# A change to a kernel

A Trainium2 kernel in raw Bass. Each change is traced through the code before it is run; then its result is given, and at the end why.

## The inputs

From the reference program:

~~~python
kernel_name = 'mk_prb_d1_jaxref_r4_7d77a6'
~~~

The reference program's inputs, by name, type and shape:

~~~text
L0_attn_queries: float32 [4, 1024, 256]
L0_attn_Wq: float32 [256, 1024]
L0_attn_Wkv: float32 [256, 2048]
L0_attn_Wout: float32 [1024, 256]
L0_attn_bout: float32 [256]
L0_ffn_w_gate: float32 [704, 256]
L0_ffn_w_up: float32 [704, 256]
L0_ffn_w_down: float32 [256, 704]
~~~

## The kernel

This version passes the check below. Parts that the changes do not touch are left out, as marked.

~~~python
from contextlib import ExitStack
import numpy as np
import concourse.bass as bass
from concourse import mybir
F32 = mybir.dt.float32
F32R = mybir.dt.float32r
I32 = mybir.dt.int32
ALU = mybir.AluOpType
ACT = mybir.ActivationFunctionType
AX = mybir.AxisListType
P = 128
BATCH, SEQ, D = 4, 1024, 256
HEADS, DH, ROT = 16, 64, 32
INNER = HEADS * DH
FF = 704
BLOCK16 = 16
TOK = BATCH * SEQ
TILES = TOK // P
DC = D // P
FT = -(-FF // P)
FPAD = FT * P
FH = FF // 2
PAIRS = INNER // P
STEPS = BATCH * PAIRS
QT = SEQ // P
WP = 3 * P
GRP = 4
GCOL = GRP * P
SCALE = DH ** -0.5
EPS = 1e-5
EXPONENT = 0x7F800000
ROUND_AT = 1.5 * 2.0 ** 22
TIE_DOWN = 1.0 + 2.0 ** -21
HI, LO = 0, 1
PARTS = ((HI, HI), (LO, HI), (HI, LO))
class Chain:
    def __init__(self, eng, sem):
        self.eng, self.sem, self.base, self.n = eng, sem, 0, 0
    def turn(self, base):
        self.base, self.n = base, 0
    def mark(self, ins):
        ins.then_inc(self.sem, 1)
        self.n += 1
    def wait(self):
        self.eng.wait_ge(self.sem, self.base + self.n)
    def link(self, ins, beside=None):
        self.mark(ins)
        if beside:
            beside()
        self.wait()
def blocks(ap):
    return ap.rearrange("p (n c) -> p n c", c=BLOCK16)
def spread(ap):
    return ap.unsqueeze(2).to_broadcast([P, ap.shape[1], BLOCK16])
def scale_steps(v, src, tmp):
    nb = src.shape[1] // BLOCK16
    amax, scale, inv = (a[:, 0:nb] for a in tmp[0:3])
# ... lines 58 to 63 left out
def block_scales(nc, chain, src, tmp, beside=()):
    for k, step in enumerate(scale_steps(nc.vector, src, tmp)):
        chain.link(step(), beside[k] if k < len(beside) else None)
def round_steps(v, m_v, src, dst, tmp):
    cols = src.shape[1]
    scale, inv = (a[:, 0:cols // BLOCK16] for a in tmp[1:3])
    y, m = (a[:, 0:cols] for a in tmp[3:5])
    return [
        lambda: v.tensor_tensor(blocks(y), blocks(src), spread(inv), ALU.mult),
        lambda: m_v.tensor_scalar(m.bitcast(I32), y.bitcast(I32), EXPONENT, None, ALU.bitwise_and),
        lambda: m_v.tensor_scalar(m, m, 1.0, ROUND_AT, ALU.max, ALU.mult),
        lambda: v.tensor_tensor(y, y, m, ALU.add),
        lambda: v.tensor_tensor(y, y, m, ALU.subtract),
        lambda: v.tensor_tensor(blocks(dst), blocks(y), spread(scale), ALU.mult),
    ]
def round_blocks(nc, chain, src, dst, tmp, beside=()):
    *steps, last = round_steps(nc.vector, nc.vector, src, dst, tmp)
    for k, step in enumerate(steps):
        chain.link(step(), beside[k] if k < len(beside) else None)
    return last()
SCALE_OPS = 4
X_OPS = SCALE_OPS + 2
H_OPS = SCALE_OPS + 3
def weights_part(nc, sb, psum, sem, io, kept):
# ... lines 88 to 94 left out
    scale = sb("scale", [P, FT * D // BLOCK16], F32)
# ... lines 96 to 103 left out
    tables_in, w_ff_in, x_in, wp_loaded = sem("tables_in"), [sem(f"w_ff_in{i}") for i in range(3)], sem("x_in"), [sem(f"wp_loaded{i}") for i in range(2)]
    pads, chain_s, quantised = sem("pads"), sem("w_chain"), sem("w_quantised")
# ... lines 106 to 109 left out
    wgT, wdT, x_all, mean, rstd = kept["wgT"], kept["wdT"], kept["x_all"], kept["mean"], kept["rstd"]
# ... lines 111 to 119 left out
    with nc.Block() as block:
        @block.sync
        def _(sp):
            full = FF // P
            for w, name in enumerate(("w_gate", "w_up")):
                rows = w_in[:, w, :].rearrange("p (t k) -> p t k", k=D)
                sp.dma_start(rows[:, 0:full, :],
                             io[name][0:full * P, :].rearrange("(t p) k -> p t k", p=P)).then_inc(w_ff_in[w], 16)
                sp.dma_start(rows[0:FF - full * P, full, :], io[name][full * P:FF, :]).then_inc(w_ff_in[w], 16)
            sp.dma_start(wd_in[:, :].rearrange("p (o k) -> p o k", o=DC)[:, :, 0:FF],
                         io["w_down"].rearrange("(o p) k -> p o k", p=P)).then_inc(w_ff_in[2], 16)
            sp.dma_start(ident[:, :], io["tables"][:, 0:P]).then_inc(tables_in, 16)
            sp.dma_start(x_all[:, :].rearrange("p (t d) -> p t d", d=D),
                         io["x"].rearrange("(t p) d -> p t d", p=P)).then_inc(x_in, 16)
            sp.dma_start(kept["bout"][:, :].rearrange("p (t d) -> p t d", d=D)[:, 0, :],
                         io["bout"].partition_broadcast(P)).then_inc(tables_in, 16)
            sp.dma_start(wo_in[:, :].rearrange("p (c n) -> p c n", c=PAIRS),
                         io["Wout"].rearrange("(c p) n -> p c n", p=P)).then_inc(wo_loaded, 16)
            for pr in range(PAIRS):
                u = pr % 2
                if pr >= 2:
                    sp.wait_ge(wp_low, pr - 1)
                sp.dma_start(wp_in[:, u, :], io["w_pairs"][pr]).then_inc(wp_loaded[u], 16)
                if pr >= 1:
                    sp.wait_ge(wp_low, pr)
                    sp.dma_start(io["wp_scratch"][pr - 1], wp_hl[:, 1 - u, :, :].bitcast(F32)).then_inc(wp_stored[1 - u], 16)
            sp.wait_ge(wp_low, PAIRS)
            sp.dma_start(io["wp_scratch"][PAIRS - 1], wp_hl[:, 1, :, :].bitcast(F32)).then_inc(wp_stored[1], 16)
            for u in range(2):
                sp.wait_ge(wp_stored[u], 16 * PAIRS // 2)
            sp.wait_ge(tables_in, 32)
        @block.gpsimd
        def _(pool):
            used, full = FF % P, FF // P
            nc.gpsimd.memset(w_in[used:P, :, full * D:FT * D], 0.0).then_inc(pads, 1)
            pool.wait_ge(pads, 1)
            nc.gpsimd.memset(wd_in[:, :].rearrange("p (o k) -> p o k", o=DC)[:, :, FF:FPAD], 0.0).then_inc(pads, 1)
            for pr in range(PAIRS):
                u = pr % 2
                pool.wait_ge(wp_high, pr + 1)
                nc.gpsimd.tensor_tensor(wp_hl[:, u, LO, :], wp_in[:, u, :], wp_hl[:, u, HI, :].bitcast(F32),
                                        ALU.subtract).then_inc(wp_low, 1)
            pool.wait_ge(wo_high, 1)
            nc.gpsimd.tensor_tensor(wo[:, LO, :], wo_in[:, :], wo[:, HI, :].bitcast(F32), ALU.subtract)
        @block.vector
        def _(dve):
            chain = Chain(dve, chain_s)
            def low_parts(n):
                dve.wait_ge(high_out, n + 1)
                for src, dst in outputs(n, *units[n]):
                    last = nc.vector.tensor_tensor(dst[LO], src, dst[HI].bitcast(F32), ALU.subtract)
                last.then_inc(low_out, 1)
            def statistics(k):
                if k == 0:
                    dve.wait_ge(x_in, 16)
                for t in range(GRP * k, GRP * (k + 1)):
                    nc.vector.bn_stats(stats[:, t, :], x_all[:, t * D:(t + 1) * D]).then_inc(stats_done, 1)
            dve.wait_ge(pads, 2)
            beside = [lambda k=k: statistics(k) for k in range(TILES // GRP)]
            for w in range(2):
                dve.wait_ge(w_ff_in[w], 32)
                block_scales(nc, chain, w_in[:, w, :], tmp)
                round_blocks(nc, chain, w_in[:, w, :], wq8[:, w, :], tmp).then_inc(quantised, 1)
                if w == 1:
                    low_parts(0)
                    low_parts(1)
            dve.wait_ge(w_ff_in[2], 16)
            block_scales(nc, chain, wd_in[:, :], tmp, beside[0:4])
            low_parts(2)
            low_parts(3)
            round_blocks(nc, chain, wd_in[:, :], wd8[:, :], tmp, beside[4:8]).then_inc(quantised, 1)
            dve.wait_ge(tables_in, 32)
            for t in range(1, GRP):
                nc.vector.tensor_copy(kept["bout"][:, t * D:(t + 1) * D], kept["bout"][:, 0:D])
            dve.wait_ge(stats_done, TILES)
            v = nc.vector
            even, odd = stats[:, :, 1], stats[:, :, 4]
            total, diff, spread, var, root = (a[:, :] for a in ln)
            chain.link(v.tensor_tensor(total, even, odd, ALU.add))
            chain.link(v.tensor_scalar(mean[:, :], total, 0.5, None, ALU.mult))
            chain.link(v.tensor_tensor(diff, even, odd, ALU.subtract))
            chain.link(v.tensor_tensor(spread, stats[:, :, 2], stats[:, :, 5], ALU.add))
            chain.link(v.scalar_tensor_tensor(out=diff, in0=diff, scalar=0.25, in1=diff, op0=ALU.mult, op1=ALU.mult))
            chain.link(v.scalar_tensor_tensor(out=var, in0=spread, scalar=1.0 / D, in1=diff, op0=ALU.mult, op1=ALU.add))
            v.tensor_scalar(var, var, EPS, None, ALU.add).then_inc(var_ready, 1)
            dve.wait_ge(sd_ready, 1)
            chain.link(v.reciprocal(root, root))
            chain.link(v.tensor_tensor(total, root, root, ALU.mult))
            chain.link(v.scalar_tensor_tensor(out=total, in0=total, scalar=-0.5, in1=var, op0=ALU.mult, op1=ALU.mult))
            chain.link(v.scalar_tensor_tensor(out=rstd[:, :], in0=total, scalar=1.5, in1=root, op0=ALU.add, op1=ALU.mult))
            for n in range(4, len(units)):
                low_parts(n)
        @block.scalar
        def _(act):
            def high_parts(n):
                act.wait_ge(turned, n + 1)
                for src, dst in outputs(n, *units[n]):
                    last = nc.scalar.activation(dst[HI], src, ACT.Copy)
                last.then_inc(high_out, 1)
            def high_pair(pr):
                u = pr % 2
                act.wait_ge(wp_loaded[u], 16 * (pr // 2 + 1))
                if pr >= 2:
                    act.wait_ge(wp_stored[u], 16 * (pr // 2))
                nc.scalar.activation(wp_hl[:, u, HI, :], wp_in[:, u, :], ACT.Copy).then_inc(wp_high, 1)
            for pairs, tiles in (((0, 1), (0, 1)), ((2, 3), (2, 3)), ((4, 5, 6, 7), ())):
                for pr in pairs:
                    high_pair(pr)
                for n in tiles:
                    high_parts(n)
            act.wait_ge(wo_loaded, 16)
            nc.scalar.activation(wo[:, HI, :], wo_in[:, :], ACT.Copy).then_inc(wo_high, 1)
            for n in range(4, len(units)):
                high_parts(n)
            act.wait_ge(var_ready, 1)
            nc.scalar.activation(ln[4][:, :], ln[3][:, :], ACT.Sqrt).then_inc(sd_ready, 1)
        @block.tensor
        def _(pe):
            pe.wait_ge(tables_in, 32)
            for n, (kind, w, c) in enumerate(units):
                pe.wait_ge(quantised, w + 1 if kind == "gu" else 3)
                if n >= 2:
                    pe.wait_ge(low_out, n - 1)
                dst = ps[n % 2]
                if kind == "gu":
                    for t in range(FT):
                        last = nc.tensor.transpose(dst[:, t * P:(t + 1) * P],
                                                   wq8[:, w, t * D + c * P:t * D + (c + 1) * P], ident[:, :])
                else:
                    for j in range(c, min(c + 4, FT)):
                        for o in range(DC):
                            at = (j - c) * D + o * P
                            last = nc.tensor.transpose(dst[:, at:at + P],
                                                       wd8[:, o * FPAD + j * P:o * FPAD + (j + 1) * P], ident[:, :])
                last.then_inc(turned, 1)
def ffn_part(nc, sb, psum, sem, io, kept):
    NG = TILES // GRP
    xn = sb("xn", [P, 2, GRP * D], F32)
# ... lines 258 to 263 left out
    xnT = sb("xnT", [P, GRP, 2, DC, P], F32R)
    xqT = sb("xqT", [P, GRP, 2, DC, P], F32R)
    sg = sb("sg", [P, FF], F32)
    h = sb("h", [P, FF], F32)
    hq = sb("hq", [P, FPAD], F32)
    hT = sb("hT", [P, 2, FT, P], F32R)
    xb = sb("xb", [P, 2, GRP * D], F32)
    res = sb("res", [P, 2, D], F32)
    turn = psum("turn", [P, 2 * 512], F32)
    x_ps = psum("x_ps", [P, 512], F32)
    gate_ps = psum("gate_ps", [P, 2, 512], F32)
    up_ps = psum("up_ps", [P, 2, 512], F32)
    down_ps = psum("down_ps", [P, 512], F32)
    chain_s, pool_chain = sem("f_chain"), sem("f_pool_chain")
    h_summed, h_rounded = sem("h_summed"), sem("h_rounded")
    pad_zero, first_ready = sem("pad_zero"), sem("first_ready")
    x_normed, x_steps, y_ready, group_ready = sem("x_normed"), sem("x_steps"), sem("y_ready"), sem("group_ready")
    x_turned, x_high, x_low = sem("x_turned"), sem("x_high"), sem("x_low")
    xn_stored = sem("xn_stored")
    bias_added = sem("bias_added")
    gate_up, silu_done, h_done, hq_ready = sem("gate_up"), sem("silu_done"), sem("h_done"), sem("hq_ready")
    h_turned, h_high, h_low, down_done = sem("h_turned"), sem("h_high"), sem("h_low"), sem("down_done")
    res_ready, res_stored = sem("res_ready"), [sem(f"res_stored{i}") for i in range(2)]
    x_all, mean, rstd, ident = kept["x_all"], kept["mean"], kept["rstd"], kept["ident"]
    wgT, wdT = kept["wgT"], kept["wdT"]
    def groups(eng, group):
        group(0, 0)
        group(1, 1)
        with eng.Fori(1, NG // 2 - 1) as n:
            group(n * 2, 0)
            group(n * 2 + 1, 1)
        group(NG - 2, 0)
        group(NG - 1, 1)
    def ahead(g, k):
        return type(g) is not int or g + k < NG
    def h_tmp(t):
        return tmp[0], scales[:, t % 2, :], *tmp[2:]
    def x_parts(t):
        for to, c0 in ((xnT, 0), (xqT, 2 * P)):
            yield to[:, t], x_ps[:, c0:c0 + 2 * P].rearrange("p (c n) -> p c n", c=DC)
    with nc.Block() as block:
        @block.vector
        def _(dve):
            chain = Chain(dve, chain_s)
            def x_step(g, u, k):
                if k == 0:
                    dve.wait_ge(x_normed, g)
                else:
                    dve.wait_ge(x_steps, X_OPS * (g - 1) + k)
                if k == SCALE_OPS:
                    dve.wait_ge(y_ready, g)
                steps = (scale_steps(nc.vector, xn[:, u, :], xtmp)
                         + round_steps(nc.gpsimd, nc.vector, xn[:, u, :], xq[:, u, :], xtmp)[1:3])
                steps[k]().then_inc(x_steps, 1)
            def normalise(g, u, t):
                if t == 0:
                    if not (type(g) is int and g < 2):
                        dve.wait_ge(x_turned, GRP * (g - 1))
                        dve.wait_ge(group_ready, g - 1)
                at = g * GRP + t
                ins = nc.vector.tensor_scalar(
                    xn[:, u, t * D:(t + 1) * D], x_all[:, bass.ds(at * D, D)], mean[:, bass.ds(at, 1)],
                    rstd[:, bass.ds(at, 1)], ALU.subtract, ALU.mult)
                if t == GRP - 1 and not (type(g) is int and g == 0):
                    ins.then_inc(x_normed, 1)
                return ins
            def low_x(n, t, i):
                if i == 0:
                    dve.wait_ge(x_high, n + 1)
                to, src = list(x_parts(t))[i]
                ins = nc.vector.tensor_tensor(to[:, LO], src, to[:, HI].bitcast(F32), ALU.subtract)
                if i == 1:
                    ins.then_inc(x_low, 1)
            def low_h(n):
                dve.wait_ge(h_high, n + 1)
                nc.vector.tensor_tensor(hT[:, LO, :, :], turn[:, 0:FPAD].rearrange("p (c n) -> p c n", c=FT),
                                        hT[:, HI, :, :].bitcast(F32), ALU.subtract).then_inc(h_low, 1)
            def add_rest(g, u, t):
                dve.wait_ge(down_done, g * GRP + t + 1)
                dve.wait_ge(bias_added, g + 1)
                if not (type(g) is int and g * GRP + t < 2):
                    dve.wait_ge(res_stored[t % 2], 16 * (g * 2 + t // 2))
                nc.vector.tensor_tensor(res[:, t % 2, :], down_ps[:, 0:D], xb[:, u, t * D:(t + 1) * D],
                                        ALU.add).then_inc(res_ready, 1)
            def group(g, u):
                chain.turn(first_ops + g * GRP * H_OPS)
                for t in range(GRP):
                    n = g * GRP + t
                    early = type(n) is int and n < 2
                    later = []
                    if t == 0 and ahead(g, 2):
                        for tile in range(GRP):
                            normalise(g + 2, u, tile)
                        later = [lambda k=k: x_step(g + 2, u, k) for k in range(SCALE_OPS)]
                    if t == 2 and ahead(g, 2):
                        later = [lambda k=k: x_step(g + 2, u, k) for k in range(SCALE_OPS, X_OPS)]
                    dve.wait_ge(silu_done, n + 1)
                    nc.vector.tensor_tensor(h[:, :].rearrange("p (a n) -> p a n", a=2),
                                            sg[:, :].rearrange("p (a n) -> p a n", a=2),
                                            up_ps[:, :, 0:FH], ALU.mult).then_inc(h_done, 1)
                    dve.wait_ge(h_done, n + 1)
                    block_scales(nc, chain, h[:, :], h_tmp(t), later)
                    if not early:
                        low_h(n - 2)
                    if not (type(n) is int and n == 0):
                        dve.wait_ge(hq_ready, n)
                    scaled, masked, bounded, summed, _, _ = round_steps(nc.vector, nc.vector, h[:, :], hq[:, 0:FF], h_tmp(t))
                    for step in (scaled, masked, bounded):
                        chain.link(step())
                    summed().then_inc(h_summed, 1)
                    if ahead(g, 1):
                        for i in range(2):
                            low_x(n + GRP, t, i)
                    if t >= 2:
                        add_rest(g, u, t - 2)
                    elif not early:
                        add_rest(g - 1, 1 - u, GRP + t - 2)
            nc.vector.memset(hq[:, FF:FPAD], 0.0).then_inc(pad_zero, 1)
            for t in range(GRP):
                chain.mark(normalise(0, 0, t))
            chain.wait()
            block_scales(nc, chain, xn[:, 0, :], tmp)
            round_blocks(nc, chain, xn[:, 0, :], xq[:, 0, :], tmp).then_inc(first_ready, 1)
            first_ops = chain.n
            for t in range(GRP):
# ... lines 389 to 391 left out
            for t in range(GRP):
                for i in range(2):
                    low_x(t, t, i)
            groups(dve, group)
            for t in (GRP - 2, GRP - 1):
                low_h(TILES - GRP + t)
                add_rest(NG - 1, 1, t)
        @block.gpsimd
        def _(pool):
            chain = Chain(pool, pool_chain)
            def x_steps_of(g, u):
                scaled, _, _, added, rounded, last = round_steps(nc.gpsimd, nc.vector, xn[:, u, :], xq[:, u, :], xtmp)
                def scale():
                    pool.wait_ge(x_steps, X_OPS * (g - 1) + SCALE_OPS)
                    scaled().then_inc(y_ready, 1)
                def add_and_subtract():
                    chain.turn((g - 1) * 2)
                    pool.wait_ge(x_steps, X_OPS * g)
                    chain.link(added())
                    chain.link(rounded())
                return scale, add_and_subtract, lambda: last().then_inc(group_ready, 1)
            def round_h(n, t):
                *_, rounded, last = round_steps(nc.gpsimd, nc.vector, h[:, :], hq[:, 0:FF], h_tmp(t))
                pool.wait_ge(h_summed, n + 1)
                rounded().then_inc(h_rounded, 1)
                if not (type(n) is int and n == 0):
                    pool.wait_ge(h_turned, n)
                pool.wait_ge(h_rounded, n + 1)
                last().then_inc(hq_ready, 1)
            def bias(g, u):
                nc.gpsimd.tensor_tensor(xb[:, u, :], x_all[:, bass.ds(g * GRP * D, GRP * D)], kept["bout"][:, :],
                                        ALU.add).then_inc(bias_added, 1)
            def group(g, u):
                x_work = x_steps_of(g + 2, u) if ahead(g, 2) else (None,) * 3
                for t in range(GRP):
                    if t == GRP - 1 and ahead(g, 1) and not (type(g) is int and g == 0):
                        pool.wait_ge(res_ready, g * GRP)
                    if t and x_work[t - 1]:
                        x_work[t - 1]()
                    if t == GRP - 1 and ahead(g, 1):
                        bias(g + 1, 1 - u)
                    round_h(g * GRP + t, t)
            for work in x_steps_of(1, 1):
                work()
            bias(0, 0)
            groups(pool, group)
        @block.scalar
        def _(act):
            def high_x(n, t):
                act.wait_ge(x_turned, n + 1)
                if t == 0 and not (type(n) is int and n == 0):
                    act.wait_ge(xn_stored, 4 * n)
                for to, src in x_parts(t):
                    ins = nc.scalar.activation(to[:, HI], src, ACT.Copy)
                ins.then_inc(x_high, 1)
            def high_h(n):
                act.wait_ge(h_turned, n + 1)
                if not (type(n) is int and n == 0):
                    act.wait_ge(down_done, n)
                nc.scalar.activation(hT[:, HI, :, :], turn[:, 0:FPAD].rearrange("p (c n) -> p c n", c=FT),
                                     ACT.Copy).then_inc(h_high, 1)
            def silu(n):
                act.wait_ge(gate_up, n + 1)
                if not (type(n) is int and n == 0):
                    act.wait_ge(h_done, n)
                nc.scalar.activation(sg[:, :].rearrange("p (a n) -> p a n", a=2), gate_ps[:, :, 0:FH],
                                     ACT.Silu).then_inc(silu_done, 1)
            def group(g, u):
                for t in range(GRP):
                    n = g * GRP + t
                    if t + 1 < GRP or ahead(g, 1):
                        silu(n + 1)
                    if ahead(g, 1):
                        high_x(n + GRP, t)
                    if not (type(n) is int and n == 0):
                        high_h(n - 1)
            for t in range(GRP):
                high_x(t, t)
            silu(0)
            groups(act, group)
            high_h(TILES - 1)
        @block.tensor
        def _(pe):
            def turn_x(n, u, t):
                if not (type(n) is int and n == 0):
                    pe.wait_ge(x_low, n)
                for i, src in enumerate((xn, xq)):
                    for c in range(DC):
                        ins = nc.tensor.transpose(x_ps[:, (DC * i + c) * P:(DC * i + c + 1) * P],
                                                  src[:, u, t * D + c * P:t * D + (c + 1) * P], ident[:, :])
                ins.then_inc(x_turned, 1)
            def gate_and_up(n, t):
                pe.wait_ge(x_low, n + 1)
                for w, ps in enumerate((gate_ps, up_ps)):
                    if not (type(n) is int and n == 0):
                        pe.wait_ge(h_done if w else silu_done, n)
                    for a in range(2):
                        k = 0
# ... lines 490 to 501 left out
            def down(n):
                pe.wait_ge(h_low, n + 1)
                if not (type(n) is int and n == 0):
                    pe.wait_ge(res_ready, n)
                k = 0
                for hs, ws in PARTS:
                    for j in range(FT):
                        ins = nc.tensor.matmul(down_ps[:, 0:D], hT[:, hs, j, :], wdT[:, ws, j * D:(j + 1) * D],
                                               start=k == 0, stop=k == 3 * FT - 1)
                        k += 1
                ins.then_inc(down_done, 1)
            def group(g, u):
                for t in range(GRP):
                    n = g * GRP + t
                    if t + 1 < GRP or ahead(g, 1):
                        gate_and_up(n + 1, (t + 1) % GRP)
                    if ahead(g, 1):
                        if t == 0:
                            pe.wait_ge(group_ready, g + 1)
                        turn_x(n + GRP, 1 - u, t)
                    if not (type(n) is int and n < 2):
                        down(n - 2)
                    if not (type(n) is int and n == 0):
                        turn_h(n - 1)
# ... lines 526 to 535 left out
        def _(sp):
            def store_x(g):
                sp.wait_ge(x_low, (g + 1) * GRP)
                sp.dma_start(io["xn_scratch"][bass.ds(g * GRP, GRP)].rearrange("t p n -> p t n"),
                             xnT[:, :, :, :, :].rearrange("p t h c n -> p t (h c n)").bitcast(F32)).then_inc(xn_stored, 16)
            def group(g, more):
                for t in range(GRP):
                    n = g * GRP + t
                    if more and t == GRP - 2:
                        store_x(g + 1)
                    sp.wait_ge(res_ready, n + 1)
                    sp.dma_start(io["part_scratch"][bass.ds(n, 1)].rearrange("t p n -> p (t n)"),
                                 res[:, t % 2, :]).then_inc(res_stored[t % 2], 16)
            store_x(0)
            with sp.Fori(0, NG - 1) as g:
                group(g, True)
            group(NG - 1, False)
            sp.wait_ge(xn_stored, 16 * NG)
            for u in range(2):
                sp.wait_ge(res_stored[u], 16 * TILES // 2)
def misc_table():
    table = {}
    def job(name, s, k):
        table[name, s, k] = len(table)
# ... lines 560 to 574 left out
ROUNDS = 8
K0, K1, Q0, Q1 = 0, 1, 2, 3
CHUNK_ROUND = {1: K0, 2: K1, 3: Q0, 5: Q1}
SLOTS = 8
UNITS = 2 * QT
HALVES = 2 * STEPS
def attention_part(nc, sb, psum, sem, io, kept):
# ... lines 582 to 615 left out
    tables_in, cleared = sem("a_tables_in"), sem("cleared")
# ... lines 617 to 629 left out
    def scoring(s):
        return 0 <= s < STEPS
    def adds_before(half):
        return half * (QT - 1)
    with nc.Block() as block:
# ... lines 635 to 701 left out
            def turn_max(s, half):
                begin("turn", s, half)
                pe.wait_ge(max_done, 2 * s + half + 1)
                nc.tensor.transpose(misc_ps[:, 0:P], max_cols[half][:, :], ident[:, :]).then_inc(misc_done, 1)
# ... lines 706 to 770 left out
            def combine(s, half):
                dve.wait_ge(half_maxed, s * UNITS + (half + 1) * QT)
                cols = max_cols[half][:, :].rearrange("p (h n) -> p h n", h=2)[:, :, 0:GRP]
                nc.vector.tensor_reduce(cols, half_max[:, half, :, :, :], axis=AX.X, op=ALU.min).then_inc(max_done, 1)
# ... lines 775 to 804 left out
            def normalise(half):
                b = half % 2
                dve.wait_ge(inv_spread[b], 32 * (half // 2 + 1))
                dve.wait_ge(o_copied, half + 1)
                if half >= 2:
                    dve.wait_ge(o_stored[b], 16 * (half // 2))
                nc.vector.tensor_tensor(o_norm[b][:, :], o_raw[b][:, :], inv_rows[b][:, :], ALU.mult).then_inc(normed, 1)
# ... lines 812 to 842 left out
        def _(pool):
            def add_rotated(s, chunk):
                n = 4 * s + chunk
                a = n % 2
                pool.wait_ge(shuffle_done, n + 1)
                if n >= 2:
                    pool.wait_ge(lo_done, n - 1)
                nc.gpsimd.tensor_tensor(turned[a][:, :], straight[a][:, :], shuffled[a][:, :], ALU.add).then_inc(turn_done, 1)
            def add_tile(n):
                half, kt = divmod(n, QT)
                if kt == 0:
                    return
                b = half % 2
                pool.wait_ge(exp_done, n + 1)
                if kt == 1:
                    if half >= 2:
                        pool.wait_ge(misc_done, job["sum", half // 2 - 1, b] + 1)
                    first = prob[(n - 1) % SLOTS][:, :, :]
                else:
                    pool.wait_ge(added, adds_before(half) + kt - 1)
                    first = acc[b][:, :, :]
                nc.gpsimd.tensor_tensor(acc[b][:, :, :], first, prob[n % SLOTS][:, :, :], ALU.add).then_inc(added, 1)
            for s in range(-2, STEPS + 1):
                for r in range(ROUNDS):
                    if scoring(s):
                        add_tile(s * UNITS + 2 * r)
                    if r - 1 in CHUNK_ROUND and scoring(s + 2):
                        add_rotated(s + 2, CHUNK_ROUND[r - 1])
                    if scoring(s):
                        add_tile(s * UNITS + 2 * r + 1)
        @block.scalar
        def _(act):
# ... lines 875 to 897 left out
            def copy_o(half):
                act.wait_ge(pv_done, (half + 1) * QT)
                if half >= 2:
                    act.wait_ge(normed, half - 1)
                nc.scalar.activation(o_raw[half % 2][:, :], o_ps[:, :], ACT.Copy).then_inc(o_copied, 1)
            def copy_sums(half):
                act.wait_ge(misc_done, job["sum", half // 2, half % 2] + 1)
                if half >= 2:
                    act.wait_ge(sum_stored, 16 * (half - 1))
                nc.scalar.activation(sum_rows[half % 2][:, :], misc_ps[:, :], ACT.Copy).then_inc(sums_copied, 1)
            for s in range(-2, STEPS + 1):
                for r in range(ROUNDS):
# ... lines 910 to 927 left out
        def _(sp):
            def load_wqk(s):
# ... lines 930 to 932 left out
                sp.dma_start(wqk[s % 2][:, :, :, :].rearrange("p h c n -> p (h c) n").bitcast(F32),
                             io["wp_scratch"][s % PAIRS].rearrange("p h (c n) -> p (h c) n", c=DC)[:, :, 0:2 * P]).then_inc(wqk_loaded[s % 2], 16)
            def load_wv(group):
                if group >= 2:
                    sp.wait_ge(misc_done, job["v", 2 * group - 3, 1] + 1)
                for j in range(2):
                    sp.dma_start(wv[group % 2][:, :, :, j, :].rearrange("p h c n -> p (h c) n").bitcast(F32),
                                 io["wp_scratch"][(2 * group + j) % PAIRS].rearrange("p h (c n) -> p (h c) n", c=DC)[:, :, 2 * P:3 * P]).then_inc(wv_loaded[group % 2], 16)
            def load_x(b, half):
                if b:
# ... lines 943 to 945 left out
                sp.dma_start(xT[:, 4 * half:4 * half + 4, :, :, :].rearrange("p t h c n -> p t (h c n)").bitcast(F32),
                             io["xn_scratch"][at:at + 4].rearrange("t p n -> p t n")).then_inc(x_loaded[half], 16)
            def store_sums(half):
                b = half % 2
# ... lines 950 to 953 left out
            def spread_inverse(half):
# ... lines 955 to 958 left out
                for head in range(2):
                    sp.dma_start(inv_rows[b][head * DH:(head + 1) * DH, :],
                                 io["inv_scratch"][b, head].partition_broadcast(DH)).then_inc(inv_spread[b], 16)
            def store_o(half):
                s, b = divmod(half, 2)
# ... lines 964 to 966 left out
            load_x(0, 0)
            sp.dma_start(rope[:, :, :].rearrange("p c n -> p (c n)"), io["tables"][:, P:P + 2 * SEQ]).then_inc(tables_in, 16)
            load_x(0, 1)
            sp.dma_start(own[:, :], io["tables"][:, P + 2 * SEQ:]).then_inc(tables_in, 16)
            load_wv(0)
            load_wqk(1)
# ... lines 973 to 994 left out
                sp.wait_ge(o_stored[b], 16 * STEPS)
def output_part(nc, sb, psum, sem, io, kept):
    wo = kept["wo"]
    o_in = [sb(f"o_in{i}", [P, PAIRS, GCOL], F32) for i in range(2)]
    o_hl = [sb(f"o_hl{i}", [P, 2, PAIRS, GCOL], F32R) for i in range(2)]
    rest = [sb(f"rest{i}", [P, GRP, D], F32) for i in range(2)]
    out = [sb(f"out{i}", [P, GRP, D], F32) for i in range(2)]
    ps = [psum(f"out_ps{i}", [P, 512], F32) for i in range(4)]
    o_loaded = [sem(f"o_loaded{i}") for i in range(2)]
    rest_loaded = [sem(f"rest_loaded{i}") for i in range(2)]
    o_high, o_low, mult_done, out_ready = sem("oh"), sem("ol"), sem("mult_done"), sem("out_ready")
    stored = [sem(f"stored{i}") for i in range(2)]
    def turns(eng, step):
        for u in range(2):
            step(0, u, True)
        with eng.Fori(1, BATCH) as b:
            for u in range(2):
                step(b, u, False)
    with nc.Block() as block:
        @block.sync
        def _(sp):
            def load(b, u, first):
                if not first:
                    sp.wait_ge(o_low, GRP * (b * 2 + u - 1))
                sp.dma_start(o_in[u][:, :, :], io["o_scratch"][bass.ds(b * PAIRS, PAIRS), :, u * GCOL:(u + 1) * GCOL]
                             .rearrange("s p n -> p s n")).then_inc(o_loaded[u], 16)
                if not first:
                    sp.wait_ge(out_ready, GRP * (b * 2 + u - 1))
                sp.dma_start(rest[u][:, :, :], io["part_scratch"][bass.ds((b * 2 + u) * GRP, GRP)]
                             .rearrange("t p n -> p t n")).then_inc(rest_loaded[u], 16)
            def store(b, u):
                sp.wait_ge(out_ready, GRP * (b * 2 + u + 1))
                sp.dma_start(io["out"][bass.ds((b * 2 + u) * GRP, GRP)].rearrange("t p n -> p t n"),
                             out[u][:, :, :]).then_inc(stored[u], 16)
            load(0, 0, True)
            load(0, 1, True)
            with sp.Fori(0, BATCH - 1) as b:
                for u in range(2):
                    load(b + 1, u, False)
                    store(b, u)
            store(BATCH - 1, 0)
            store(BATCH - 1, 1)
            for u in range(2):
                sp.wait_ge(stored[u], 16 * BATCH)
        @block.scalar
        def _(act):
            def step(b, u, first):
                act.wait_ge(o_loaded[u], 16 * (b + 1))
                if not first:
                    act.wait_ge(mult_done, GRP * (b * 2 + u - 1))
                for t in range(GRP):
                    nc.scalar.activation(o_hl[u][:, HI, :, t * P:(t + 1) * P], o_in[u][:, :, t * P:(t + 1) * P],
                                         ACT.Copy).then_inc(o_high, 1)
            turns(act, step)
        @block.vector
        def _(dve):
            def split(n, u):
                for t in range(GRP):
                    cols = slice(t * P, (t + 1) * P)
                    dve.wait_ge(o_high, n * GRP + t + 1)
                    nc.vector.tensor_tensor(o_hl[u][:, LO, :, cols], o_in[u][:, :, cols],
                                            o_hl[u][:, HI, :, cols].bitcast(F32), ALU.subtract).then_inc(o_low, 1)
            def sums(b, u, first):
                dve.wait_ge(rest_loaded[u], 16 * (b + 1))
                if not first:
                    dve.wait_ge(stored[u], 16 * b)
                for t in range(GRP):
                    dve.wait_ge(mult_done, (b * 2 + u) * GRP + t + 1)
                    nc.vector.tensor_tensor(out[u][:, t, :], ps[t][:, 0:D], rest[u][:, t, :], ALU.add).then_inc(out_ready, 1)
            split(0, 0)
            split(1, 1)
            sums(0, 0, True)
            split(2, 0)
            sums(0, 1, True)
            split(3, 1)
            sums(1, 0, False)
            with dve.Fori(2, BATCH) as b:
                split(b * 2, 0)
                sums(b - 1, 1, False)
                split(b * 2 + 1, 1)
                sums(b, 0, False)
            sums(BATCH - 1, 1, False)
        @block.tensor
        def _(pe):
            def step(b, u, first):
                for t in range(GRP):
                    pe.wait_ge(o_low, (b * 2 + u) * GRP + t + 1)
                    if not (first and u == 0):
                        pe.wait_ge(out_ready, (b * 2 + u - 1) * GRP + t + 1)
                    k = 0
                    for os, ws in PARTS:
                        for c in range(PAIRS):
                            ins = nc.tensor.matmul(ps[t][:, 0:D], o_hl[u][:, os, c, t * P:(t + 1) * P],
                                                   wo[:, ws, c * D:(c + 1) * D], start=k == 0, stop=k == 3 * PAIRS - 1)
                            k += 1
                    ins.then_inc(mult_done, 1)
            turns(pe, step)
def build(nc, io):
    with ExitStack() as whole:
        def keep(name, shape, dt):
            return whole.enter_context(nc.sbuf_tensor(name, shape, dt))
        def sem(name):
            return whole.enter_context(nc.semaphore(name))
        kept = {
            "ident": keep("ident", [P, P], F32),
            "wo": keep("wo", [P, 2, PAIRS * D], F32R),
        }
        def part(body):
            with ExitStack() as ctx:
                body(nc,
                     lambda name, shape, dt: ctx.enter_context(nc.sbuf_tensor(name, shape, dt)),
                     lambda name, shape, dt: ctx.enter_context(nc.psum_tensor(name, shape, dt)),
                     sem, io, kept)
        with ExitStack() as early:
            def hold(name, shape, dt):
                kept[name] = early.enter_context(nc.sbuf_tensor(name, shape, dt))
            hold("bout", [P, GRP * D], F32)
            hold("x_all", [P, TILES * D], F32)
            hold("mean", [P, TILES], F32)
            hold("rstd", [P, TILES], F32)
            hold("wgT", [P, 2, DC, 2, FF], F32R)
            hold("wdT", [P, 2, FT * D], F32R)
            part(weights_part)
            part(ffn_part)
        part(attention_part)
        part(output_part)
def shape_constants():
# ... lines 1122 to 1132 left out
def kernel(L0_attn_queries, L0_attn_Wq, L0_attn_Wkv, L0_attn_Wout, L0_attn_bout, L0_ffn_w_gate, L0_ffn_w_up, L0_ffn_w_down):
    import concourse.bacc as bacc
    from concourse.bass_utils import run_bass_kernel_spmd
    def by_pair(w):
        return np.asarray(w).reshape(DC, P, PAIRS, P).transpose(2, 1, 0, 3)
# ... lines 1138 to 1151 left out
    io = {k[len("in_"):]: nc.dram_tensor(k, a.shape, F32, kind="ExternalInput").ap() for k, a in arrays.items()}
    io["out"] = nc.dram_tensor("out", (TILES, P, D), F32, kind="ExternalOutput").ap()
    io["wp_scratch"] = nc.dram_tensor("wp_scratch", (PAIRS, P, 2, DC * WP), F32).ap()
    io["xn_scratch"] = nc.dram_tensor("xn_scratch", (TILES, P, 2 * DC * P), F32).ap()
    io["part_scratch"] = nc.dram_tensor("part_scratch", (TILES, P, D), F32).ap()
    io["o_scratch"] = nc.dram_tensor("o_scratch", (STEPS, P, SEQ), F32).ap()
    io["sum_scratch"] = nc.dram_tensor("sum_scratch", (2, 2, GCOL), F32).ap()
    io["inv_scratch"] = nc.dram_tensor("inv_scratch", (2, 2, GCOL), F32).ap()
# ... lines 1160 to 1163 left out
~~~

## The check

Each version is built for the chip and then run in the instruction-level simulator with its race detector on. The run must end, and the outputs must be finite and agree with the reference within bounds. A version can fail by a data race, a semaphore race, a deadlock, NaN or inf, wrong values, a read of memory that it has not written, or a refusal by the build. The simulator fills memory that was never written with NaN and refuses most reads of bytes that still belong to an earlier tile. The race detector takes semaphore waits and drains, with what follows from them, as order. Queue order serves between TensorE's matmuls and transposes, except in the row-tile case below; on another engine it does not order a compute instruction's write after an earlier compute instruction's read, whatever the distance. It also counts as data races, when nothing orders them, two engines on one PSUM bank and 32-partition quadrant, reads included; two matmuls from different row tiles of one tiling mode into one bank and quadrant; and two Pool instructions in which different Q7 cores both read or both write the same 16 partitions, the cores being counted from each operand's start partition. A wait on an engine's compute instruction covers its earlier compute instructions. Most reads of SBUF or PSUM bytes last written under another tensor's name are refused, padding included.

## Change 1, to the kernel above

~~~diff
--- before.py
+++ after.py
@@ -131,8 +131,6 @@
             sp.dma_start(ident[:, :], io["tables"][:, 0:P]).then_inc(tables_in, 16)
             sp.dma_start(x_all[:, :].rearrange("p (t d) -> p t d", d=D),
                          io["x"].rearrange("(t p) d -> p t d", p=P)).then_inc(x_in, 16)
-            sp.dma_start(kept["bout"][:, :].rearrange("p (t d) -> p t d", d=D)[:, 0, :],
-                         io["bout"].partition_broadcast(P)).then_inc(tables_in, 16)
             sp.dma_start(wo_in[:, :].rearrange("p (c n) -> p c n", c=PAIRS),
                          io["Wout"].rearrange("(c p) n -> p c n", p=P)).then_inc(wo_loaded, 16)
             for pr in range(PAIRS):
@@ -147,7 +145,7 @@
             sp.dma_start(io["wp_scratch"][PAIRS - 1], wp_hl[:, 1, :, :].bitcast(F32)).then_inc(wp_stored[1], 16)
             for u in range(2):
                 sp.wait_ge(wp_stored[u], 16 * PAIRS // 2)
-            sp.wait_ge(tables_in, 32)
+            sp.wait_ge(tables_in, 16)
         @block.gpsimd
         def _(pool):
             used, full = FF % P, FF // P
@@ -188,9 +186,7 @@
             low_parts(2)
             low_parts(3)
             round_blocks(nc, chain, wd_in[:, :], wd8[:, :], tmp, beside[4:8]).then_inc(quantised, 1)
-            dve.wait_ge(tables_in, 32)
-            for t in range(1, GRP):
-                nc.vector.tensor_copy(kept["bout"][:, t * D:(t + 1) * D], kept["bout"][:, 0:D])
+            dve.wait_ge(tables_in, 16)
             dve.wait_ge(stats_done, TILES)
             v = nc.vector
             even, odd = stats[:, :, 1], stats[:, :, 4]
@@ -207,6 +203,8 @@
             chain.link(v.tensor_tensor(total, root, root, ALU.mult))
             chain.link(v.scalar_tensor_tensor(out=total, in0=total, scalar=-0.5, in1=var, op0=ALU.mult, op1=ALU.mult))
             chain.link(v.scalar_tensor_tensor(out=rstd[:, :], in0=total, scalar=1.5, in1=root, op0=ALU.add, op1=ALU.mult))
+            dve.wait_ge(chain_s, chain.n)
+            v.scalar_tensor_tensor(out=kept["shift"][:, :], in0=mean[:, :], scalar=-1.0, in1=rstd[:, :], op0=ALU.mult, op1=ALU.mult)
             for n in range(4, len(units)):
                 low_parts(n)
         @block.scalar
@@ -235,7 +233,7 @@
             nc.scalar.activation(ln[4][:, :], ln[3][:, :], ACT.Sqrt).then_inc(sd_ready, 1)
         @block.tensor
         def _(pe):
-            pe.wait_ge(tables_in, 32)
+            pe.wait_ge(tables_in, 16)
             for n, (kind, w, c) in enumerate(units):
                 pe.wait_ge(quantised, w + 1 if kind == "gu" else 3)
                 if n >= 2:
@@ -267,7 +265,6 @@
     h = sb("h", [P, FF], F32)
     hq = sb("hq", [P, FPAD], F32)
     hT = sb("hT", [P, 2, FT, P], F32R)
-    xb = sb("xb", [P, 2, GRP * D], F32)
     res = sb("res", [P, 2, D], F32)
     turn = psum("turn", [P, 2 * 512], F32)
     x_ps = psum("x_ps", [P, 512], F32)
@@ -280,20 +277,14 @@
     x_normed, x_steps, y_ready, group_ready = sem("x_normed"), sem("x_steps"), sem("y_ready"), sem("group_ready")
     x_turned, x_high, x_low = sem("x_turned"), sem("x_high"), sem("x_low")
     xn_stored = sem("xn_stored")
-    bias_added = sem("bias_added")
     gate_up, silu_done, h_done, hq_ready = sem("gate_up"), sem("silu_done"), sem("h_done"), sem("hq_ready")
     h_turned, h_high, h_low, down_done = sem("h_turned"), sem("h_high"), sem("h_low"), sem("down_done")
     res_ready, res_stored = sem("res_ready"), [sem(f"res_stored{i}") for i in range(2)]
     x_all, mean, rstd, ident = kept["x_all"], kept["mean"], kept["rstd"], kept["ident"]
     wgT, wdT = kept["wgT"], kept["wdT"]
     def groups(eng, group):
-        group(0, 0)
-        group(1, 1)
-        with eng.Fori(1, NG // 2 - 1) as n:
-            group(n * 2, 0)
-            group(n * 2 + 1, 1)
-        group(NG - 2, 0)
-        group(NG - 1, 1)
+        for g in range(NG):
+            group(g, g % 2)
     def ahead(g, k):
         return type(g) is not int or g + k < NG
     def h_tmp(t):
@@ -308,6 +299,8 @@
             def x_step(g, u, k):
                 if k == 0:
                     dve.wait_ge(x_normed, g)
+                    if g >= 2:
+                        dve.wait_ge(group_ready, g - 1)
                 else:
                     dve.wait_ge(x_steps, X_OPS * (g - 1) + k)
                 if k == SCALE_OPS:
@@ -316,15 +309,11 @@
                          + round_steps(nc.gpsimd, nc.vector, xn[:, u, :], xq[:, u, :], xtmp)[1:3])
                 steps[k]().then_inc(x_steps, 1)
             def normalise(g, u, t):
-                if t == 0:
-                    if not (type(g) is int and g < 2):
-                        dve.wait_ge(x_turned, GRP * (g - 1))
-                        dve.wait_ge(group_ready, g - 1)
                 at = g * GRP + t
                 ins = nc.vector.tensor_scalar(
-                    xn[:, u, t * D:(t + 1) * D], x_all[:, bass.ds(at * D, D)], mean[:, bass.ds(at, 1)],
-                    rstd[:, bass.ds(at, 1)], ALU.subtract, ALU.mult)
-                if t == GRP - 1 and not (type(g) is int and g == 0):
+                    xn[:, u, t * D:(t + 1) * D], x_all[:, at * D:(at + 1) * D], mean[:, at:at + 1],
+                    rstd[:, at:at + 1], ALU.subtract, ALU.mult)
+                if t == GRP - 1 and g:
                     ins.then_inc(x_normed, 1)
                 return ins
             def low_x(n, t, i):
@@ -338,13 +327,6 @@
                 dve.wait_ge(h_high, n + 1)
                 nc.vector.tensor_tensor(hT[:, LO, :, :], turn[:, 0:FPAD].rearrange("p (c n) -> p c n", c=FT),
                                         hT[:, HI, :, :].bitcast(F32), ALU.subtract).then_inc(h_low, 1)
-            def add_rest(g, u, t):
-                dve.wait_ge(down_done, g * GRP + t + 1)
-                dve.wait_ge(bias_added, g + 1)
-                if not (type(g) is int and g * GRP + t < 2):
-                    dve.wait_ge(res_stored[t % 2], 16 * (g * 2 + t // 2))
-                nc.vector.tensor_tensor(res[:, t % 2, :], down_ps[:, 0:D], xb[:, u, t * D:(t + 1) * D],
-                                        ALU.add).then_inc(res_ready, 1)
             def group(g, u):
                 chain.turn(first_ops + g * GRP * H_OPS)
                 for t in range(GRP):
@@ -352,8 +334,6 @@
                     early = type(n) is int and n < 2
                     later = []
                     if t == 0 and ahead(g, 2):
-                        for tile in range(GRP):
-                            normalise(g + 2, u, tile)
                         later = [lambda k=k: x_step(g + 2, u, k) for k in range(SCALE_OPS)]
                     if t == 2 and ahead(g, 2):
                         later = [lambda k=k: x_step(g + 2, u, k) for k in range(SCALE_OPS, X_OPS)]
@@ -374,10 +354,6 @@
                     if ahead(g, 1):
                         for i in range(2):
                             low_x(n + GRP, t, i)
-                    if t >= 2:
-                        add_rest(g, u, t - 2)
-                    elif not early:
-                        add_rest(g - 1, 1 - u, GRP + t - 2)
             nc.vector.memset(hq[:, FF:FPAD], 0.0).then_inc(pad_zero, 1)
             for t in range(GRP):
                 chain.mark(normalise(0, 0, t))
@@ -395,7 +371,6 @@
             groups(dve, group)
             for t in (GRP - 2, GRP - 1):
                 low_h(TILES - GRP + t)
-                add_rest(NG - 1, 1, t)
         @block.gpsimd
         def _(pool):
             chain = Chain(pool, pool_chain)
@@ -418,22 +393,14 @@
                     pool.wait_ge(h_turned, n)
                 pool.wait_ge(h_rounded, n + 1)
                 last().then_inc(hq_ready, 1)
-            def bias(g, u):
-                nc.gpsimd.tensor_tensor(xb[:, u, :], x_all[:, bass.ds(g * GRP * D, GRP * D)], kept["bout"][:, :],
-                                        ALU.add).then_inc(bias_added, 1)
             def group(g, u):
                 x_work = x_steps_of(g + 2, u) if ahead(g, 2) else (None,) * 3
                 for t in range(GRP):
-                    if t == GRP - 1 and ahead(g, 1) and not (type(g) is int and g == 0):
-                        pool.wait_ge(res_ready, g * GRP)
                     if t and x_work[t - 1]:
                         x_work[t - 1]()
-                    if t == GRP - 1 and ahead(g, 1):
-                        bias(g + 1, 1 - u)
                     round_h(g * GRP + t, t)
             for work in x_steps_of(1, 1):
                 work()
-            bias(0, 0)
             groups(pool, group)
         @block.scalar
         def _(act):
@@ -444,6 +411,19 @@
                 for to, src in x_parts(t):
                     ins = nc.scalar.activation(to[:, HI], src, ACT.Copy)
                 ins.then_inc(x_high, 1)
+            def normalise(g, u):
+                act.wait_ge(x_turned, GRP * (g - 1))
+                act.wait_ge(group_ready, g - 1 if type(g) is int and g == 2 else g - 2)
+                for t in range(GRP):
+                    at = g * GRP + t
+                    ins = nc.scalar.activation(xn[:, u, t * D:(t + 1) * D], x_all[:, bass.ds(at * D, D)], ACT.Identity,
+                                               bias=kept["shift"][:, bass.ds(at, 1)], scale=rstd[:, bass.ds(at, 1)])
+                ins.then_inc(x_normed, 1)
+            def copy_rest(g, t):
+                act.wait_ge(down_done, g * GRP + t + 1)
+                if not (type(g) is int and g * GRP + t < 2):
+                    act.wait_ge(res_stored[t % 2], 16 * (g * 2 + t // 2))
+                nc.scalar.activation(res[:, t % 2, :], down_ps[:, 0:D], ACT.Copy).then_inc(res_ready, 1)
             def high_h(n):
                 act.wait_ge(h_turned, n + 1)
                 if not (type(n) is int and n == 0):
@@ -463,13 +443,22 @@
                         silu(n + 1)
                     if ahead(g, 1):
                         high_x(n + GRP, t)
+                    if t >= 2:
+                        copy_rest(g, t - 2)
+                    elif not (type(n) is int and n < 2):
+                        copy_rest(g - 1, GRP + t - 2)
                     if not (type(n) is int and n == 0):
                         high_h(n - 1)
+                if ahead(g, 3):
+                    normalise(g + 3, 1 - u)
             for t in range(GRP):
                 high_x(t, t)
+            normalise(2, 0)
             silu(0)
             groups(act, group)
+            copy_rest(NG - 1, GRP - 2)
             high_h(TILES - 1)
+            copy_rest(NG - 1, GRP - 1)
         @block.tensor
         def _(pe):
             def turn_x(n, u, t):
@@ -998,10 +987,13 @@
     o_in = [sb(f"o_in{i}", [P, PAIRS, GCOL], F32) for i in range(2)]
     o_hl = [sb(f"o_hl{i}", [P, 2, PAIRS, GCOL], F32R) for i in range(2)]
     rest = [sb(f"rest{i}", [P, GRP, D], F32) for i in range(2)]
+    x_in = [sb(f"out_x{i}", [P, GRP, D], F32) for i in range(2)]
+    bout = sb("bout", [P, D], F32)
     out = [sb(f"out{i}", [P, GRP, D], F32) for i in range(2)]
     ps = [psum(f"out_ps{i}", [P, 512], F32) for i in range(4)]
     o_loaded = [sem(f"o_loaded{i}") for i in range(2)]
     rest_loaded = [sem(f"rest_loaded{i}") for i in range(2)]
+    bout_in, x_added, rest_ready = sem("bout_in"), sem("x_added"), sem("rest_ready")
     o_high, o_low, mult_done, out_ready = sem("oh"), sem("ol"), sem("mult_done"), sem("out_ready")
     stored = [sem(f"stored{i}") for i in range(2)]
     def turns(eng, step):
@@ -1022,11 +1014,14 @@
                     sp.wait_ge(out_ready, GRP * (b * 2 + u - 1))
                 sp.dma_start(rest[u][:, :, :], io["part_scratch"][bass.ds((b * 2 + u) * GRP, GRP)]
                              .rearrange("t p n -> p t n")).then_inc(rest_loaded[u], 16)
+                sp.dma_start(x_in[u][:, :, :], io["x"][bass.ds((b * 2 + u) * GRP * P, GRP * P), :]
+                             .rearrange("(t p) d -> p t d", p=P)).then_inc(rest_loaded[u], 16)
             def store(b, u):
                 sp.wait_ge(out_ready, GRP * (b * 2 + u + 1))
                 sp.dma_start(io["out"][bass.ds((b * 2 + u) * GRP, GRP)].rearrange("t p n -> p t n"),
                              out[u][:, :, :]).then_inc(stored[u], 16)
             load(0, 0, True)
+            sp.dma_start(bout[:, :], io["bout"].partition_broadcast(P)).then_inc(bout_in, 16)
             load(0, 1, True)
             with sp.Fori(0, BATCH - 1) as b:
                 for u in range(2):
@@ -1046,6 +1041,17 @@
                     nc.scalar.activation(o_hl[u][:, HI, :, t * P:(t + 1) * P], o_in[u][:, :, t * P:(t + 1) * P],
                                          ACT.Copy).then_inc(o_high, 1)
             turns(act, step)
+        @block.gpsimd
+        def _(pool):
+            def step(b, u, first):
+                pool.wait_ge(rest_loaded[u], 32 * (b + 1))
+                n = b * 2 + u
+                nc.gpsimd.tensor_tensor(x_in[u][:, :, :], x_in[u][:, :, :], bout[:, :].unsqueeze(1).to_broadcast([P, GRP, D]),
+                                        ALU.add).then_inc(x_added, 1)
+                pool.wait_ge(x_added, n + 1)
+                nc.gpsimd.tensor_tensor(rest[u][:, :, :], rest[u][:, :, :], x_in[u][:, :, :], ALU.add).then_inc(rest_ready, 1)
+            pool.wait_ge(bout_in, 16)
+            turns(pool, step)
         @block.vector
         def _(dve):
             def split(n, u):
@@ -1055,7 +1061,7 @@
                     nc.vector.tensor_tensor(o_hl[u][:, LO, :, cols], o_in[u][:, :, cols],
                                             o_hl[u][:, HI, :, cols].bitcast(F32), ALU.subtract).then_inc(o_low, 1)
             def sums(b, u, first):
-                dve.wait_ge(rest_loaded[u], 16 * (b + 1))
+                dve.wait_ge(rest_ready, b * 2 + u + 1)
                 if not first:
                     dve.wait_ge(stored[u], 16 * b)
                 for t in range(GRP):
@@ -1108,10 +1114,10 @@
         with ExitStack() as early:
             def hold(name, shape, dt):
                 kept[name] = early.enter_context(nc.sbuf_tensor(name, shape, dt))
-            hold("bout", [P, GRP * D], F32)
             hold("x_all", [P, TILES * D], F32)
             hold("mean", [P, TILES], F32)
             hold("rstd", [P, TILES], F32)
+            hold("shift", [P, TILES], F32)
             hold("wgT", [P, 2, DC, 2, FF], F32R)
             hold("wdT", [P, 2, FT * D], F32R)
             part(weights_part)
~~~

### Trace

**1. The hunks, in order.**
- Weights: the `bout` DMA, its copies and the buffer go. `tables_in` waits fall from 32 to 16 on SP, DVE and PE. DVE adds `shift = -mean*rstd`, [P, 32].
- FFN buffers: `xb` and `bias_added` go. `groups` becomes eight unrolled calls (NG = 32/4 = 8).
- FFN DVE: `x_step` gains a `group_ready` wait. `normalise` loses its waits and serves groups 0 and 1. `add_rest` goes.
- FFN Pool: `bias` and its `res_ready` wait go.
- FFN ACT: gains `normalise` (xn, `x_normed`) and `copy_rest` (`down_ps`, res, `res_ready`).
- Output: new `out_x0/1`, `bout`, `bout_in`, `x_added`, `rest_ready`. `rest_loaded` gets 32 per load. A Pool block adds x + bout into `rest`. DVE waits on `rest_ready`.

**2. Weights part.** One DMA now increments `tables_in` (ident), so 16 is its full count for all three waits. `shift` reads `mean` and `rstd`, each written by a `chain.link` that waits; `dve.wait_ge(chain_s, chain.n)` repeats the last wait with base 0. The operands are SBUF fp32 tensors with the immediate -1.0, in the same form as the line above it. `shift` carries no increment and is read by ACT in the next Block. The unchanged Pool write of `wo[:, LO, :]` is likewise unmarked, and PE reads it in a later part that has no semaphore for it, so the Block end must order such writes. The same boundary covers ACT reading `x_all` and `rstd`; DVE has waited for `x_in`.

**3. Do two engines on `x_normed` make a semaphore race?** DVE raises it once, for group 1 (`t == GRP - 1 and g`), and ACT raises it for groups 2 to 7. If ACT came first, DVE's wait for 1 could be met wrongly. ACT's first call, `normalise(2, 0)`, waits `group_ready` 1. Pool raises that in `x_steps_of(1, 1)` after `x_steps` 6, and DVE raised those steps after `x_step(1, 1, 0)` waited `x_normed` 1. The calls in the DVE prologue are left out, but Pool's waits need those six steps. DVE's increment and wait both precede ACT's. Later increments come from ACT alone.

**4. WAR on xn and xq.**
- `normalise(2, 0)` overwrites group 0's xn. `x_turned` 4 covers PE's four tiles. DVE's reads precede `first_ready`, but its PE wait is not printed. `group_ready` 1 gives the order anyway: Pool's step follows `x_step(1)` on DVE, whose source line comes after `round_blocks(...)` on group 0, and a wait on an engine's compute instruction covers its earlier compute instructions.
- `normalise(3, 1)`, at the end of group 0, waits `x_turned` 8 and `group_ready` 1, so group 1's DVE and Pool reads are over.
- `normalise(4, 0)` waits 12 and 2. The last, `normalise(7, 1)`, comes at the end of group 4 and waits 24 and 5, which is group 5's completion.
- Pool's `last` for group g overwrites xq of group g-2. DVE's old `x_turned` wait is gone, but the order runs ACT `x_turned` → `x_normed` → DVE `x_step` → `x_steps` → Pool.
- `xtmp` reuse: `x_step(g, u, 0)` now waits `group_ready` g-1 itself, so Pool's last use for the previous group is over.

**5. Can ACT's early waits deadlock?** `normalise(2, 0)` needs `group_ready` 1, which needs only DVE and Pool steps on group 1. It also needs `x_turned` 4, already required by `high_x(3, 3)`. It precedes `silu(0)`, and DVE needs `x_normed` 2 only in tile 0 after `silu_done` 1.

At the group boundary, DVE tile 4 needs `x_normed` 3, issued after ACT's tile 3. That tile needs `high_x(7)`, down 1 and turn_h 2. They rest on DVE tiles 2 and 3 and on Pool's `round_h(2)`, none on DVE tile 4. A middle case, tile 8 with `x_normed` 4 and `group_ready` 3, has the same shape: Pool's group 1 gives the latter from `x_steps` 18, reached in DVE tile 6.

**6. `copy_rest` order.** At n = 2 ACT runs silu(3), high_x(6), copy_rest tile 0, high_h(1). Copy 0 needs `down_done` 1. PE's `down(0)` needs `h_low` 1, which DVE tile 2 supplies after `h_high` 1 from ACT n = 1. `high_h(1)` then waits `h_turned` 2, which PE issues after `down(0)`. PE's `down(1)` needs `res_ready` 1, already given by copy 0.

At the end the loop has copied tile 29. Then come copy 30, `high_h(31)` and copy 31. `down(30)` needs `res_ready` 30 and `h_low` 31, and `high_h(30)` ran in the loop. `down(31)` needs `res_ready` 31, given by copy 30. Part of PE's tail is not printed; this order fits either placement of turn_h(31) against down(30).

**7. Waits removed with `add_rest`.** DVE no longer waits `down_done`. Is `hT[:, LO]` still safe? `low_h(n)` waits `h_high` n+1, and ACT's `high_h(n)` waited `down_done` n. `down_ps` is guarded by `down_done` before ACT reads and `res_ready` before PE rewrites.

Slots of res: tile 2 waits `res_stored[0]` 16, tile 4 waits 32, tile 31 waits `16 * (14 + 1)` = 240 on slot 1, which is fifteen earlier stores. Each count is full.

SP must not block behind ACT: `high_x(8, 0)` waits `xn_stored` 32, so `store_x(1)`, which SP issues after `res_ready` 2. Copy 1 comes at ACT n = 3, before that wait at n = 4. At n = 8 the need is 48, after `res_ready` 6, and copy 5 was at n = 7.

**8. New ACT operands.** Identity takes `bias` and `scale` as [P, 1] SBUF slices; the Trainium skill's ScalarE page allows per-partition pointer operands for both, applied as one fused multiply-add, and lists identity among the filler in every table set. x*rstd - mean*rstd differs from the former form by fp32 rounding. Near a quantising tie a few values could move one step; the exact bounds are not printed, so this is a small residual risk.

**9. Output loads.** `io["x"]` is two-dimensional by its earlier rearrange; a 512-row slice splits into four tiles of 128. The last, b = 3, u = 1, starts at 7*512 = 3584 and ends at 4096 = TOK. `rest_loaded[u]` gets two increments of 16, and Pool waits `32 * (b + 1)`, the full sum.

Can a later load add early? A repeat load on slot u waits `out_ready` of the earlier chunk: SP's load(1, 0) waits 4*(2-1) = 4, all of chunk 0. DVE gave those after `rest_ready` 1, after Pool's wait. So neither the semaphore nor `rest`/`x_in` is hit early.

**10. Output Pool and DVE.** `x_in` is updated in place; the second instruction waits `x_added` n+1 (1, 2, then to 8) before reading it, and both start at partition 0 in SBUF. `bout` is loaded under its own name and waited at 16. DVE waits `rest_ready` 2b+u+1, and in its loop `sums(b - 1, 1)` gives 2b, the chunk's own number. SP's loads 0 and 1 depend on nothing later, so no cycle arises. The output still adds projection, down, x and bout once each.

**11. Space.** FFN drops 8 KiB of `xb` and 4 KiB of `bout` for 128 bytes. Output totals about 137.5 KiB per partition, below the limit.

**12. Weighing.** No fault was found. The riskiest new access is ACT's overwrite of xn two groups ahead, together with the shared `x_normed`; it is closed by `act.wait_ge(group_ready, g - 1 if type(g) is int and g == 2 else g - 2)` beside the `x_turned` wait. What remains is the rounding change and the unprinted prologue lines. The forecast is a pass.

Verdict before the run: it passes the check (chance of passing: 88 in 100).

### Result

The version passed the check. It also gave the right result on a Trainium2 chip.

## Why change 1 passed

A near version failed with a data race:

~~~text
RaceCondition: Single-core race (core 0)
WRITE(x_scale) without proper synchronization with prior op READ(x_scale) which is Pool instruction #30, but this WRITE is only synchronized with Pool instructions through #29.
Prior Instruction I-1276 :  PL TensorTensor out=[dt.float32@xq_set:[[2048, 128], [1, 1024]]] in=[dt.float32@x_y_set:[[1024, 128], [1, 1024]], dt.float32@x_scale_set:[[64, 128], [1, 64], [0, 16]]] op=AluOpType.mult  update:S[group_ready]++1
[cut]
~~~

From that version to this one:

~~~diff
--- before.py
+++ after.py
@@ -300,4 +300,6 @@
                 if k == 0:
                     dve.wait_ge(x_normed, g)
+                    if g >= 2:
+                        dve.wait_ge(group_ready, g - 1)
                 else:
                     dve.wait_ge(x_steps, X_OPS * (g - 1) + k)
~~~

The easiest place to break is the scratch shared by successive x groups. In the near version, Pool's `last()` for one group reads `x_scale` and raises `group_ready`, while a write of `x_scale` lacks that order. The name `x_scale_set` is likely `xtmp[1]`, the scale that `round_steps` takes from `tmp[1:3]`; the writer's id is cut, and it is likely a scale step of the next group on DVE.

Before the change, DVE's `normalise` held `dve.wait_ge(group_ready, g - 1)` ahead of those steps. Moving `normalise` to ACT took it off DVE. ACT waits only `g - 2` for g of 3 and above, so `x_normed` does not imply that Pool finished group g - 1. For group 3, ACT waits `group_ready` 1, but the scratch is free at 2. DVE's last Pool wait before that step is `hq_ready` 3, whose instruction directly precedes group 2's `last()` in Pool order. That fits "only synchronized with Pool instructions through #29".

Here `dve.wait_ge(group_ready, g - 1)` sits in `x_step` at k = 0 and restores the order. The deciding rule comes from the check as described: order comes from semaphore waits and drains, with what follows from them, and a wait on an engine's compute instruction covers its earlier compute instructions, not its later ones. No deadlock follows: Pool's own waits for group 2 end at `x_steps` 12, reached in DVE tile 2, and the `round_h(2)` ahead of its `last()` raises `hq_ready` 3, which DVE tile 3 already waits for.

The trace in hindsight. The forecast was right. Step 4 decided it: "`xtmp` reuse: `x_step(g, u, 0)` now waits `group_ready` g-1 itself" is the line whose absence made the near version race. The last step named the xn overwrite and the shared `x_normed` as the riskiest access; the near run shows the `xtmp` reuse failing without its wait, a risk that step 4 had closed. Steps 3 and 4 leaned on a DVE prologue that is partly left out, and step 6 on an unprinted part of PE's tail; the pass shows no fault there. The rounding doubt of step 8 is settled for the inputs tested.

To carry over. When work that carried a wait moves from one engine to another, check every buffer which that wait also protected on the old engine, shared scratch included, and compare the count the new engine waits for with the count that frees it.
